# A change to a kernel

A Trainium2 kernel in raw Bass. Each change is traced through the code before it is run; then its result is given, and at the end why.

## The inputs

From the reference program:

~~~python
kernel_name = 'mk_adj_ffn_d1_adj_r2_1f863c'
_drawn_inputs = setup_inputs
def setup_inputs(seed: int=0):
    np.random.seed(seed)
    _w = jnp.asarray
    def _rec_inputs():
        import jax
        import jax.numpy as jnp
        _gk = jax.random.key(seed)
        x = -0.0002928 + 1 * jax.random.normal(jax.random.fold_in(_gk, 1), (32, 256, 256), jnp.float32)
        _a = jax.random.bernoulli(jax.random.fold_in(_gk, 2), 0.0625, (256, 256))
        adj = _a.astype(jnp.int32)
        return (x, adj)
    x, adj = _rec_inputs()
    def _L0_gnn_setup():
        import jax, jax.numpy as jnp
        import numpy as np
        D_MODEL = 256
        NUM_HEADS = 8
        D_HEAD = D_MODEL // NUM_HEADS
        B, N = (4, 1024)
        key = jax.random.key(seed)
        ks = jax.random.split(key, 10)
        s = 1.0 / np.sqrt(D_MODEL)
        inp = {'h': jax.random.normal(ks[0], (B, N, D_MODEL), dtype=jnp.float32), 'adj': jax.random.randint(ks[1], (N, N), 0, 2, dtype=jnp.int32), 'Wq': jax.random.uniform(ks[2], (D_MODEL, D_MODEL), jnp.float32, -s, s), 'bq': jax.random.uniform(ks[3], (D_MODEL,), jnp.float32, -s, s), 'Wk': jax.random.uniform(ks[4], (D_MODEL, D_MODEL), jnp.float32, -s, s), 'bk': jax.random.uniform(ks[5], (D_MODEL,), jnp.float32, -s, s), 'Wv': jax.random.uniform(ks[6], (D_MODEL, D_MODEL), jnp.float32, -s, s), 'bv': jax.random.uniform(ks[7], (D_MODEL,), jnp.float32, -s, s), 'Wo': jax.random.uniform(ks[8], (D_MODEL, D_MODEL), jnp.float32, -s, s), 'bo': jax.random.uniform(ks[9], (D_MODEL,), jnp.float32, -s, s)}
        return inp
    _L0_gnn_all = _L0_gnn_setup()
    _L0_gnn_in = {k: v for k, v in _L0_gnn_all.items() if k in ('Wq', 'bq', 'Wk', 'bk', 'Wv', 'bv', 'Wo', 'bo')}
    del _L0_gnn_all
    def _L0_ffn_setup():
        import jax, jax.numpy as jnp
        import numpy as np
        NEXPERTS = 16
        key = jax.random.key(seed)
        k1, k2, k3, k4 = jax.random.split(key, 4)
        B, S, D = (4, 1024, 256)
        E, Sets, F = (16, 4, 32)
        scale = 0.02
        return {'x': jax.random.normal(k1, (B, S, D), dtype=jnp.float32), 'controller': jax.random.normal(k2, (D, E, Sets), dtype=jnp.float32) * scale, 'f1': jax.random.normal(k3, (D, E, Sets, F), dtype=jnp.float32) * scale, 'f2': jax.random.normal(k4, (E, Sets, F, D), dtype=jnp.float32) * scale}
    _L0_ffn_all = _L0_ffn_setup()
    _L0_ffn_in = {k: v for k, v in _L0_ffn_all.items() if k in ('controller', 'f1', 'f2')}
    del _L0_ffn_all
    return {'x': x, 'adj': adj, 'L0_gnn_Wq': _L0_gnn_in['Wq'], 'L0_gnn_bq': _L0_gnn_in['bq'], 'L0_gnn_Wk': _L0_gnn_in['Wk'], 'L0_gnn_bk': _L0_gnn_in['bk'], 'L0_gnn_Wv': _L0_gnn_in['Wv'], 'L0_gnn_bv': _L0_gnn_in['bv'], 'L0_gnn_Wo': _L0_gnn_in['Wo'], 'L0_gnn_bo': _L0_gnn_in['bo'], 'L0_ffn_controller': _L0_ffn_in['controller'], 'L0_ffn_f1': _L0_ffn_in['f1'], 'L0_ffn_f2': _L0_ffn_in['f2']}
def setup_inputs(seed=0):
    import zlib
    import numpy as np
    out = dict(_drawn_inputs(seed))
    spreads = {}
    factors = {'L0_gnn_bq': 28.886, 'L0_gnn_bk': 64.0, 'L0_gnn_bv': 2.804}
    for name, (base, spread) in spreads.items():
        noise = np.random.default_rng([zlib.crc32(name.encode()), seed]).standard_normal(out[name].shape)
        drawn = base * np.exp(spread * noise) if base else spread * noise
        out[name] = jnp.asarray(drawn.astype(out[name].dtype))
    for name, factor in factors.items():
        out[name] = (out[name] * factor).astype(out[name].dtype)
    return out
~~~

## The kernel

This version passes the check below. Parts that the changes do not touch are left out, as marked.

~~~python
from contextlib import ExitStack
import numpy as np
# ... lines 3 to 8 stand in the diff
ACT = mybir.ActivationFunctionType
AX = mybir.AxisListType
P = 128
HEADS = 8
EPS = 1e-5
MASKED = -3.0e38
T = 16
def gnn_moe_kernel(nc, x, adj, Wq, bq, Wk, bk, Wv, bv, Wo, bo, controller, f1, f2, out):
    B, N, D = x.shape
    DH = D // HEADS
    KT = D // P
    QT = N // P
    G = HEADS * DH // P
    HPG = P // DH
    PAIRS = HEADS // 2
    SCALE = float(1.0 / np.sqrt(DH))
    TILES = B * N // P
    ES = controller.shape[1] * controller.shape[2]
    F = f1.shape[3]
    CT = 16
    CHUNKS = TILES // CT
    UT = 4
    UNITS = CT // UT
    GPT = P // T
    CG = CT * GPT
# ... lines 34 to 40 left out
    def by_expert(c, tile):
        first = c * CG + GPT * tile
        rows = slice(first, first + GPT) if isinstance(c, int) else bass.ds(first, GPT)
        return scratch[rows, :].rearrange("(c two) (e d) -> (two e) c d", two=2, d=D)
    xt = x.rearrange("b (t p) d -> p (b t) d", p=P)
    ot = out.rearrange("b (t p) d -> p (b t) d", p=P)
    with ExitStack() as ctx:
        def sb(name, shape, dt=F32):
            return ctx.enter_context(nc.sbuf_tensor(name, shape, dt))
        def sem(name):
            return ctx.enter_context(nc.semaphore(name))
        X1 = sb("X1", [P, TILES, D])
        f1s = sb("f1s", [P, KT, ES, F])
        f2s = sb("f2s", [P, QUADS, D])
        ctl = sb("ctl", [P, KT, 2, ES])
        tie = sb("tie", [P, 1, T])
        ident = sb("ident", [P, P])
# ... lines 58 to 113 stand in the diff
        Ob = bank[6]
        M = (bank[7], bank[3])
        w_in = sem("w_in")
        ffn_in = sem("ffn_in")
        x_in = [sem("x_in0"), sem("x_in1")]
        consts = sem("consts")
        zeroed = sem("zeroed")
        setup_dve = sem("setup_dve")
        wt_ready = sem("wt_ready")
        wt_saved = sem("wt_saved")
        dve_chain = sem("dve_chain")
        act_chain = sem("act_chain")
        ln_done = sem("ln_done")
        bo_added = sem("bo_added")
# ... lines 128 to 133 stand in the diff
        exp_done = sem("exp_done")
        pt_ready = sem("pt_ready")
        pt_dve = sem("pt_dve")
# ... lines 137 to 139 left out
        rbc_ready, rbc_saved = sem("rbc_ready"), sem("rbc_saved")
        onorm_done = sem("onorm_done")
        wo_ready = sem("wo_ready")
        res_done = sem("res_done")
# ... lines 144 to 161 left out
        def wait(eng, s, value):
            if isinstance(value, int) and value <= 0:
                return
            eng.wait_ge(s, value)
        def batches(eng, body):
            body(0, 0, False)
            body(1, 1, False)
            with eng.Fori(1, B // 2 - 1) as i:
                for par in range(2):
# ... lines 171 to 176 stand in the diff
            t, k = divmod(m, 2)
            tile = u * UT + t
            src = bank[4 + (8 * u + m) % 3][:, :].rearrange("p (g e) -> p g e", e=ES)
            return copy(XS[:, k, :, GPT * tile:GPT * tile + GPT].rearrange("p e g -> p g e"), src)
        def one_hot_block(half, j):
            r = slice(32 * j, 32 * j + 32)
            return (permBD[r, half, :, j, :],
                    bank[3][r, half * 2 * P:(half + 1) * 2 * P].rearrange("p (t e) -> p t e", t=2))
        def inner_block(q, j):
            r = slice(32 * j, 32 * j + 32)
# ... lines 187 to 204 stand in the diff
            sp.dma_start(f2s[:, :, :], f2.rearrange("e s f d -> (e s f) d").rearrange("(q p) d -> p q d", p=P))\
              .then_inc(ffn_in, 16)
            def move(c, q):
                n = c * QUADS + q
                wait(sp, st_dve, n + 1)
                wait(sp, st_act, n + 1)
                for j in range(4):
                    sp.dma_start(by_group(c, q, j), stage[32 * j:32 * j + 32, q % 2, :, :]).then_inc(moved[q % 2], 16)
            def gather(c, tile):
                if tile < 2:
                    for m in moved:
                        wait(sp, m, (c + 1) * (QUADS // 2) * 64)
                else:
                    wait(sp, sc_ready, c * (CT // 2) + tile // 2)
                sp.dma_start(XR[:, tile % 2, :, :], by_expert(c, tile)).then_inc(gathered[tile % 2], 16)
            def store(c, s):
                n = c * (CT // 2) + s
                wait(sp, fin_done, n + 1)
                tiles = slice(2 * n, 2 * n + 2) if isinstance(n, int) else bass.ds(n * 2, 2)
                sp.dma_start(ot[:, tiles, :], X1[:, tiles, :]).then_inc(out_done, 16)
            with sp.Fori(0, CHUNKS) as c:
                for q in range(QUADS):
                    move(c, q)
                for s in range(CT // 2):
# ... lines 229 to 232 left out
                store(c, CT // 2 - 1)
            sp.wait_ge(out_done, CHUNKS * (CT // 2) * 16)
        @block.gpsimd
        def _(pool):
            nc.gpsimd.memset(ident[:, :], 0.0).then_inc(consts, 1)
            nc.gpsimd.memset(identb[:, :], 0.0).then_inc(consts, 1)
            pool.wait_ge(consts, 2)
# ... lines 240 to 246 stand in the diff
            values = np.linspace(0.0, 1e-6, T).astype(np.float32)
            for t in range(T):
                nc.gpsimd.memset(tie[:, 0, t:t + 1], float(values[t])).then_inc(zeroed, 1)
# ... lines 250 to 256 stand in the diff
                n = c * UNITS + u
                wait(pool, perm_done, n + 1)
                wait(pool, sc_ready, (c - 1) * (CT // 2) + 2 * u + 2)
                nc.gpsimd.tensor_tensor(permT[:, u * UT * P:(u + 1) * UT * P], one[:, u % 2, :], one[:, u % 2, :],
                                        ALU.mult).then_inc(kept, 1)
            for u in range(UNITS):
                keep(0, u)
            with pool.Fori(1, CHUNKS) as c:
                for u in range(UNITS):
                    keep(c, u)
        @block.tensor
        def _(pe):
# ... lines 269 to 287 stand in the diff
                for g in range(G):
                    for k in range(KT):
                        last = nc.tensor.matmul(m[:, g * N:g * N + N], WT[:, w, k, g * P:g * P + P], hT[:, k, :],
                                                start=(k == 0), stop=(k == KT - 1))
# ... lines 292 to 321 stand in the diff
                    o = h - 2
                    bb, o = (b, o) if o >= 0 else (prev(b), o + 8)
                    if o % 4 == 3:
# ... lines 325 to 327 left out
                    for k in range(QT):
                        for t in range(QT):
                            last = nc.tensor.transpose(PTb[h % 2][:, k * N + t * P:k * N + t * P + P],
                                                       Ps[:, pr % 2, t, h % 2, k * P:k * P + P], ident[:, :])
                    last.then_inc(pt_ready, 1)
            def pv(b, par, g):
                wait(pe, pt_dve, b * 6 + 3 * g + 3)
                wait(pe, pt_act, b * 2 + g + 1)
                if g == 0:
                    wait(pe, onorm_done, b)
                    wait(pe, v_saved, b + 1)
                for k in range(QT):
                    for j in range(HPG):
                        h = g * HPG + j
                        last = nc.tensor.matmul(Ob[32 * j:32 * j + 32, g * N:g * N + N],
                                                Vs[:, par, k, h * DH:h * DH + DH], PTs[:, h, k * N:k * N + N],
                                                start=(k == 0), stop=(k == QT - 1))
                last.then_inc(pv_ready, 1)
# ... lines 346 to 352 stand in the diff
                                                   rexp[:, t, g * P:g * P + P], ident[:, :])
                last.then_inc(rbc_ready, 1)
            def o_project(b):
                wait(pe, onorm_done, b + 1)
                wait(pe, rbc_saved, b + 1)
                for t in range(QT):
                    for g in range(G):
                        last = nc.tensor.matmul(M[0][:, t * D:t * D + D], OT[:, g, t * P:t * P + P], WT[:, 3, g, :],
                                                start=(g == 0), stop=(g == G - 1))
                last.then_inc(wo_ready, 1)
# ... lines 363 to 390 stand in the diff
            pv(B - 1, 1, 1)
# ... lines 392 to 398 stand in the diff
                for k in range(KT):
                    for t in range(UT):
                        last = nc.tensor.transpose(bank[k][:, t * P:t * P + P],
                                                   h2[:, par, t, k * P:k * P + P], ident[:, :])
                last.then_inc(h2T_ready, 1)
            def logits(n):
                wait(pe, h2T_saved, n + 1)
                wait(pe, perm_done, n)
                for k in range(KT):
                    last = nc.tensor.matmul(bank[2][:, :], ctl[:, k, :, :], h2T[:, k, :],
                                            start=(k == 0), stop=(k == KT - 1))
# ... lines 410 to 418 left out
            def select(c, u, t):
# ... lines 420 to 423 left out
                for k in range(KT):
# ... lines 425 to 431 left out
                    nc.tensor.matmul(bank[4 + m % 3][:, :], h2[:, u % 2, t, k * P:k * P + P],
                                     permBD[:, half, t % 2, :, :], start=True, stop=True).then_inc(sel_ready, 1)
# ... lines 434 to 455 left out
            def scatter(c, s):
# ... lines 457 to 461 left out
                for tt in range(2):
                    wait(pe, gathered[tt], (n + 1) * 16)
                    for j in range(4):
                        pr = (2 * s + tt) * 4 + j
# ... lines 466 to 506 left out
            for s in range(CT // 2):
                scatter(CHUNKS - 1, s)
        @block.scalar
        def _(act):
            for t, b in ((bqs, bq), (bks, bk)):
                act.dma_start(t[:, :], b.rearrange("(g p) -> p g", p=P), allow_slow_non_contiguous=True).then_inc(w_in, 16)
            act.dma_start(bvb[:, :, :], bv.partition_broadcast(P).unsqueeze(1).broadcast_to([P, 2, D])).then_inc(w_in, 16)
            act.dma_start(bob[:, :, :], bo.partition_broadcast(P).unsqueeze(1).broadcast_to([P, 2, D])).then_inc(w_in, 16)
            act.wait_ge(w_in, 16 * 9)
# ... lines 516 to 541 stand in the diff
                else:
                    wait(act, pt_ready, b * 8 + 2 * (pr - 2) + 2)
                if pr == 0:
                    wait(act, rexp_done, b)
                for t in range(QT):
                    wait(act, max_done, b * 8 + 2 * pr + t + 1)
                    for h in range(2):
                        last = nc.scalar.activation(Ps[:, pr % 2, t, h, :], S[(2 * pr + t) % 3][:, h * N:h * N + N],
                                                    ACT.Exp, bias=nmax[:, pr % 2, t, h:h + 1],
                                                    accum_out=sums[:, 2 * pr + h, t:t + 1])
                    last.then_inc(exp_done, 1)
            def save_pt(b, h):
                wait(act, pt_ready, b * 8 + h + 1)
                wait(act, pv_ready, 2 * b + h // 4 - 1)
# ... lines 556 to 581 stand in the diff
            def save_h2T(n):
                wait(act, h2T_ready, n + 1)
                wait(act, perm_done, n)
                for k in range(KT):
                    last = nc.scalar.copy(h2T[:, k, :], bank[k][:, :])
                last.then_inc(h2T_saved, 1)
            def save_one_hot(n, half):
                wait(act, pbt_ready, n + 1)
                wait(act, sel_ready, n * 8 - 4 + 4 * half)
                for j in (0, 1):
                    last = nc.scalar.copy(*one_hot_block(half, j))
                last.then_inc(pbd_act, 1)
            def save_selected(c, u, m):
                wait(act, sel_ready, (c * UNITS + u) * 8 + m + 1)
                copy_selected(nc.scalar.copy, u, m).then_inc(sel_act, 1)
# ... lines 597 to 608 left out
            def experts(c):
                def save_inner(q):
                    wait(act, in_ready, c * QUADS + q + 1)
                    wait(act, f2_ready, (c * QUADS + q) * 2 - 2)
                    for j in (0, 1):
                        dst, src = inner_block(q, j)
                        last = nc.scalar.activation(dst, src, ACT.Relu)
                    last.then_inc(in_act, 1)
                save_inner(0)
                for q in range(QUADS):
                    if q + 1 < QUADS:
                        save_inner(q + 1)
# ... lines 621 to 627 stand in the diff
            for u in range(UNITS):
                unit(0, u, True)
            experts(0)
            with act.Fori(1, CHUNKS - 1) as c:
# ... lines 632 to 638 left out
        def _(dve):
            chain = [0, 0]
            def link(ins):
                chain[1] += 1
                ins.then_inc(dve_chain, 1)
                dve.wait_ge(dve_chain, chain[0] + chain[1])
            dve.wait_ge(w_in, 16 * 9)
            link(nc.vector.tensor_scalar(adjf, adjs, 0, None, ALU.not_equal))
            link(nc.vector.tensor_reduce(nanv[:, 0, :], adjf, AX.X, ALU.max))
            link(nc.vector.reciprocal(nanv[:, 1, :], nanv[:, 0, :]))
            link(nc.vector.tensor_tensor(nanv[:, 1, :], nanv[:, 1, :], nanv[:, 0, :], ALU.mult))
# ... lines 650 to 684 stand in the diff
                                                   root[:, 1, t:t + 1], ALU.subtract, ALU.mult)
                last.then_inc(ln_done, 1)
            def save_v(b, par):
# ... lines 688 to 700 stand in the diff
                nc.vector.tensor_copy(PTs[:, h, :], PTb[h % 2][:, :]).then_inc(pt_dve, 1)
            def reciprocals(b):
                wait(dve, exp_done, b * 8 + 8)
                link(nc.vector.reciprocal(rsum[:, :, :], sums[:, :, :]))
                for t in range(QT):
                    last = nc.vector.tensor_scalar(
                        rexp[:, t, :].rearrange("p (h d) -> p h d", h=HEADS),
                        rsum[:, :, t:t + 1].broadcast_to([P, HEADS, DH]), nanv[:, 1, t:t + 1], None, ALU.mult)
                last.then_inc(rexp_done, 1)
# ... lines 710 to 771 stand in the diff
                wait(dve, sel_ready, n * 8 - 8)
                for t in range(UT):
                    tile = n * UT + t
                    if isinstance(n, int):
                        mean, r = mv2[:, tile, 0:1], root[:, 1, tile:tile + 1]
                    else:
                        mean = mv2[:, bass.ds(tile, 1), 0:1].rearrange("p a b -> p (a b)")
                        r = root[:, 1, bass.ds(tile, 1)]
                    last = nc.vector.tensor_scalar(h2[:, par, t, :], xtile(tile), mean, r, ALU.subtract, ALU.mult)
                last.then_inc(h2_done, 1)
            def one_hot(n, par):
                wait(dve, log_ready, n + 1)
                link(nc.vector.tensor_tensor(LT.rearrange("p (g t) -> p g t", t=T),
                                             bank[2][:, :].rearrange("p (g t) -> p g t", t=T),
# ... lines 786 to 805 left out
            def finish(c, s):
                n = c * (CT // 2) + s
                wait(dve, sc_ready, n + 1)
                xb = X1[:, 2 * n:2 * n + 2, :] if isinstance(n, int) else X1[:, bass.ds(n * 2, 2), :]
# ... lines 810 to 830 left out
            def experts(c):
                def save_inner(q):
                    wait(dve, in_ready, c * QUADS + q + 1)
                    wait(dve, f2_ready, (c * QUADS + q) * 2 - 2)
                    for j in (2, 3):
                        dst, src = inner_block(q, j)
                        last = nc.vector.tensor_scalar(dst, src, 0.0, None, ALU.max)
                    last.then_inc(in_dve, 1)
                save_inner(0)
                for q in range(QUADS):
                    if q + 1 < QUADS:
                        save_inner(q + 1)
# ... lines 843 to 849 stand in the diff
            save_one_hot(0, 0)
            save_one_hot(0, 1)
# ... lines 852 to 854 left out
            with dve.Fori(1, CHUNKS - 1) as c:
# ... lines 856 to 861 left out
            for s in range(CT // 2):
# ... lines 863 to 866 left out
def kernel(**inputs):
# ... lines 868 to 875 left out
    shape = inputs['x'].shape
# ... lines 877 to 880 left out
~~~

## The check

Each version is built for the chip and then run in the instruction-level simulator with its race detector on. The run must end, and the outputs must be finite and agree with the reference within bounds. A version can fail by a data race, a semaphore race, a deadlock, NaN or inf, wrong values, a read of memory that it has not written, or a refusal by the build. The simulator fills memory that was never written with NaN and refuses most reads of bytes that still belong to an earlier tile.

## Change 1, to the kernel above

~~~diff
--- before.py
+++ after.py
@@ -3,6 +3,7 @@
 import concourse.bass as bass
 from concourse import mybir
 F32 = mybir.dt.float32
+F32R = mybir.dt.float32r
 BF16 = mybir.dt.bfloat16
 I32 = mybir.dt.int32
 ALU = mybir.AluOpType
@@ -58,56 +59,54 @@
         identb = sb("identb", [P, P], BF16)
         stats = sb("stats", [P, 2, 6])
         mv = sb("mv", [P, QT, 2])
+        newt = sb("newt", [P, 1])
         mvr = sb("mvr", [P, QT, 2])
         mv2 = sb("mv2", [P, TILES, 2])
         root = sb("root", [P, 4, TILES])
         gmax = sb("gmax", [P, UT * GPT])
-        region = sb("region", [P, KT * ES * CG])
-        at = [0]
-        def part(*shape):
-            n = int(np.prod(shape))
-            v = region[:, at[0]:at[0] + n]
-            at[0] += n
-            names = "abcd"[:len(shape)]
-            if len(shape) > 1:
-                v = v.rearrange(f"p ({' '.join(names)}) -> p {' '.join(names)}",
-                                **{k: s for k, s in zip(names, shape)})
+        bqs = sb("bqs", [P, G])
+        bks = sb("bks", [P, G])
+        nmax = sb("nmax", [P, 2, QT, 2])
+        sums = sb("sums", [P, HEADS, QT])
+        rsum = sb("rsum", [P, HEADS, QT])
+        nanv = sb("nanv", [P, 2, QT])
+        floor = (nc.sbuf_base + 31) // 32 * 32
+        at = [floor]
+        def place(name, shape, dt=F32):
+            v = nc.alloc_sbuf_tensor_at(name, shape, dt, offset=at[0])
+            at[0] += int(np.prod(shape[1:])) * (2 if dt == BF16 else 4)
             return v
-        KPad = part(2, G, HPG, N)
-        PTs = part(HEADS, QT * N)
-        Ps = part(2, QT, 2, N)
-        WT = part(4, KT, D)
-        QTs = part(2, G, N)
-        Vs = part(2, QT, D)
-        hT = part(KT, N)
-        rexp = part(QT, D)
-        rbc = part(G, N)
-        bqs = part(G)
-        bks = part(G)
-        nmax = part(2, QT, 2)
-        sums = part(HEADS, QT)
-        rsum = part(HEADS, QT)
-        nanv = part(2, QT)
-        assert at[0] <= KT * ES * CG
-        XS = region[:, :].rearrange("p (k e g) -> p k e g", k=KT, e=ES)
-        h2 = sb("work", [P, 2, UT, D])
-        hn = h2[:, 0, 0:QT, :]
-        OT = h2[:, 0, 2:2 + G, :]
-        wtmp = h2[:, 1, :, :]
-        wtmp2 = h2[:, 0, :, :]
-        h2T = sb("h2T", [P, KT, UT * P])
+        parts = place("parts", [P, 4, G, N], F32R)
+        stack = place("stack", [P, 2, HPG, 2, G * N], F32R)
+        PTs = place("PTs", [P, HEADS, QT * N])
+        Ps = place("Ps", [P, 2, QT, 2, N])
+        WT = place("WT", [P, 4, KT, D])
+        Vs = place("Vs", [P, 2, QT, D])
+        hT = place("hT", [P, KT, N])
+        rexp = place("rexp", [P, QT, D])
+        rbc = place("rbc", [P, G, N])
+        hn = place("hn", [P, QT, D])
+        OT = place("OT", [P, G, N])
+        bvb = place("bvb", [P, 2, D])
+        bob = place("bob", [P, 2, D])
+        maskb = place("maskb", [P, QT, 2, N], BF16)
+        attention_end = at[0]
+        wtmp = PTs[:, 0:4, :].rearrange("p h (a d) -> p (h a) d", a=2)
+        adjs = PTs[:, 4, :].bitcast(I32).rearrange("p (t k) -> p t k", t=QT)
+        adjf = PTs[:, 5, :].rearrange("p (t k) -> p t k", t=QT)
+        at[0] = floor
+        XS = place("XS", [P, KT, ES, CG])
+        h2 = place("h2", [P, 2, UT, D])
+        h2T = place("h2T", [P, KT, UT * P])
         LT = h2T[:, 0, :]
-        one = sb("one", [P, 2, UT * P])
-        permT = sb("permT", [P, CT * P])
-        permBD = sb("permBD", [P, 2, 2, 4, P])
-        innerBD = sb("innerBD", [P, 2, 4, 4, 32])
-        stage = sb("stage", [P, 2, 4, D])
+        permT = place("permT", [P, CT * P])
+        stage = place("stage", [P, 2, 4, D])
         XR = stage
-        bvb = stage[:, 0, 0:2, :]
-        bob = stage[:, 0, 2:4, :]
-        maskb = stage[:, 1, 0:2, :].bitcast(BF16).rearrange("p a (b k) -> p a b k", b=2)
-        adjs = permT[:, 0:QT * N].bitcast(I32).rearrange("p (t k) -> p t k", t=QT)
-        adjf = permT[:, 512:512 + QT * N].rearrange("p (t k) -> p t k", t=QT)
+        assert at[0] >= attention_end
+        one = place("one", [P, 2, UT * P])
+        permBD = place("permBD", [P, 2, 2, 4, P])
+        innerBD = place("innerBD", [P, 2, 4, 4, 32])
+        assert at[0] <= nc.sbuf_usable_end
         bank = [ctx.enter_context(nc.psum_tensor(f"bank{i}", [P, 512], F32)) for i in range(8)]
         S = bank[0:3]
         PTb = bank[4:6]
@@ -128,6 +127,8 @@
         hT_ready, hT_saved = sem("hT_ready"), sem("hT_saved")
         q_ready, q_saved = sem("q_ready"), sem("q_saved")
         k_ready, k_saved = sem("k_ready"), sem("k_saved")
+        q_high, k_high = sem("q_high"), sem("k_high")
+        stacked = [[sem("stacked00"), sem("stacked01")], [sem("stacked10"), sem("stacked11")]]
         v_ready, v_saved = sem("v_ready"), sem("v_saved")
         s_ready = sem("s_ready")
         max_done = sem("max_done")
@@ -171,6 +172,8 @@
                     body(i * 2 + par, par, False)
             body(B - 2, 0, False)
             body(B - 1, 1, True)
+        def xbatch(v, b):
+            return v[:, b * QT:b * QT + QT, :] if isinstance(b, int) else v[:, bass.ds(b * QT, QT), :]
         def prev(b):
             return b - 1
         def copy_selected(copy, u, m):
@@ -187,18 +190,31 @@
             return innerBD[r, q % 2, :, j, :], bank[q % 2][r, 0:CG].rearrange("p (g i) -> p g i", g=4)
         @block.sync
         def _(sp):
-            for k, W in enumerate((Wq, Wk)):
+            for k, W in enumerate((Wq, Wk, Wv, Wo)):
                 sp.dma_start(wtmp[:, 2 * k:2 * k + 2, :], W.rearrange("(t p) i -> p t i", p=P)).then_inc(w_in, 16)
-            for k, W in enumerate((Wv, Wo)):
-                sp.dma_start(wtmp2[:, 2 * k:2 * k + 2, :], W.rearrange("(t p) i -> p t i", p=P)).then_inc(w_in, 16)
             sp.dma_start(adjs, adj.rearrange("(t p) k -> p t k", p=P)).then_inc(w_in, 16)
-            sp.dma_start(X1[:, 0:QT, :], xt[:, 0:QT, :]).then_inc(x_in[0], 16)
-            sp.dma_start(X1[:, QT:2 * QT, :], xt[:, QT:2 * QT, :]).then_inc(x_in[1], 16)
-            with sp.Fori(1, B // 2) as i:
+            def load_x(b, par):
+                wait(sp, x_in[par], (b - par) * 8)
+                sp.dma_start(xbatch(X1, b), xbatch(xt, b)).then_inc(x_in[par], 16)
+            def stack_parts(b, par):
+                wait(sp, q_saved, b + 1)
+                wait(sp, k_saved, b + 1)
+                for j in range(HPG):
+                    src = parts[32 * j:32 * j + 32, :, :, :].rearrange("p s g n -> p s (g n)")
+                    for r, chosen in enumerate((slice(0, 3, 2), slice(0, 4, 3), slice(1, 3, 1), slice(1, 4, 2))):
+                        sp.dma_start(stack[32 * r:32 * r + 32, par, j, :, :].bitcast(F32), src[:, chosen, :].bitcast(F32))\
+                            .then_inc(stacked[par][j // 2], 16)
+            for b in range(4):
+                load_x(b, b % 2)
+            stack_parts(0, 0)
+            stack_parts(1, 1)
+            with sp.Fori(1, B // 2 - 1) as i:
                 for par in range(2):
-                    sp.wait_ge(x_in[par], i * 16)
-                    b = i * 2 + par
-                    sp.dma_start(X1[:, bass.ds(b * QT, QT), :], xt[:, bass.ds(b * QT, QT), :]).then_inc(x_in[par], 16)
+                    load_x(i * 2 + (2 + par), par)
+                for par in range(2):
+                    stack_parts(i * 2 + par, par)
+            stack_parts(B - 2, 0)
+            stack_parts(B - 1, 1)
             sp.dma_start(f1s[:, :, :, :], f1.rearrange("(t p) e s f -> p t (e s) f", p=P)).then_inc(ffn_in, 16)
             for half in range(2):
                 sp.dma_start(ctl[:, :, half, :], controller.rearrange("(t p) e s -> p t (e s)", p=P)).then_inc(ffn_in, 16)
@@ -240,7 +256,6 @@
             for m in (ident, identb):
                 nc.gpsimd.affine_select(out=m[:, :], in_=m[:, :], compare_op=ALU.not_equal, fill=1.0, base=0,
                                         pattern=[[-1, P]], channel_multiplier=1).then_inc(consts, 1)
-            nc.gpsimd.memset(KPad, 0.0).then_inc(zeroed, 1)
             nc.gpsimd.memset(permBD[:, :, :, :, :], 0.0).then_inc(zeroed, 1)
             nc.gpsimd.memset(innerBD[:, :, :, :, :], 0.0).then_inc(zeroed, 1)
             nc.gpsimd.memset(one[:, :, :], 0.0).then_inc(zeroed, 1)
@@ -250,7 +265,7 @@
             pool.wait_ge(w_in, 16 * 9)
             def add_bo(b, par, last):
                 wait(pool, ln_done, b + 1)
-                xb = X1[:, bass.ds(b * QT, QT), :] if not isinstance(b, int) else X1[:, b * QT:b * QT + QT, :]
+                xb = xbatch(X1, b)
                 nc.gpsimd.tensor_tensor(xb, xb, bob[:, :, :], ALU.add).then_inc(bo_added, 1)
             batches(pool, add_bo)
             def keep(c, u):
@@ -269,19 +284,21 @@
             pe.wait_ge(consts, 4)
             pe.wait_ge(w_in, 16 * 9)
             for k in range(4):
-                src = wtmp if k < 2 else wtmp2
                 for ob in range(KT):
                     for ib in range(KT):
                         last = nc.tensor.transpose(bank[k][:, ib * D + ob * P:ib * D + ob * P + P],
-                                                   src[:, 2 * (k % 2) + ob, ib * P:ib * P + P], ident[:, :])
+                                                   wtmp[:, 2 * k + ob, ib * P:ib * P + P], ident[:, :])
                 last.then_inc(wt_ready, 1)
             pe.wait_ge(wt_saved, 4)
             def h_transpose(b):
                 wait(pe, ln_done, b + 1)
-                wait(pe, v_saved, b)
+                if isinstance(b, int) and b < 3:
+                    wait(pe, hT_saved, b)
+                else:
+                    wait(pe, res_done, b - 2)
                 for t in range(QT):
                     for k in range(KT):
-                        last = nc.tensor.transpose(M[1][:, k * N + t * P:k * N + t * P + P],
+                        last = nc.tensor.transpose(M[0][:, k * N + t * P:k * N + t * P + P],
                                                    hn[:, t, k * P:k * P + P], ident[:, :])
                 last.then_inc(hT_ready, 1)
             def project(w, m, ready):
@@ -292,30 +309,32 @@
                 last.then_inc(ready, 1)
             def q_project(b):
                 wait(pe, hT_saved, b + 1)
+                wait(pe, v_saved, b)
                 project(0, M[1], q_ready)
             def k_project(b):
-                wait(pe, res_done, b - 1)
-                project(1, M[0], k_ready)
+                wait(pe, q_saved, b + 1)
+                project(1, M[1], k_ready)
             def v_project(b):
-                wait(pe, q_saved, b + 1)
+                wait(pe, k_saved, b + 1)
                 for t in range(QT):
                     for k in range(KT):
                         last = nc.tensor.matmul(M[1][:, t * D:t * D + D], hT[:, k, t * P:t * P + P], WT[:, 2, k, :],
                                                 start=(k == 0), stop=(k == KT - 1))
                 last.then_inc(v_ready, 1)
             def scores(b, par, pr):
-                g, j = divmod(2 * pr, HPG)
-                if pr == 0:
-                    wait(pe, q_saved, b + 1)
-                    wait(pe, k_saved, b + 1)
+                if pr < 2:
+                    wait(pe, stacked[par][pr], 128 * (b // 2 + 1) if isinstance(b, int) else (b - par) * 64 + 128)
                 for t in range(QT):
                     n = 2 * pr + t
                     before = n - 3 if n > 2 else (-2, -1, -3)[n]
                     wait(pe, exp_done, b * 8 + before + 1)
                     s = S[n % 3]
                     nc.tensor.matmul(s[:, :], identb[:, :], maskb[:, t, :, :], start=True, stop=False)
-                    nc.tensor.matmul(s[:, :], QTs[:, par, g, t * P:t * P + P], KPad[:, par, g, j:j + 2, :],
-                                     start=False, stop=True).then_inc(s_ready, 1)
+                    for h in range(2):
+                        g, j = divmod(2 * pr + h, HPG)
+                        last = nc.tensor.matmul(s[:, h * N:h * N + N], stack[:, par, j, 0, g * N + t * P:g * N + t * P + P],
+                                                stack[:, par, j, 1, g * N:g * N + N], start=False, stop=(h == 1))
+                    last.then_inc(s_ready, 1)
             def p_transpose(b, par, pr):
                 wait(pe, exp_done, b * 8 + 2 * pr + 2)
                 for h in (2 * pr, 2 * pr + 1):
@@ -346,7 +365,9 @@
             def r_transpose(b, last):
                 wait(pe, rexp_done, b + 1)
                 if not last:
-                    wait(pe, k_saved, b + 2)
+                    wait(pe, hT_saved, b + 3)
+                else:
+                    wait(pe, res_done, b)
                 for g in range(G):
                     for t in range(QT):
                         last = nc.tensor.transpose(M[0][:, g * N + t * P:g * N + t * P + P],
@@ -363,28 +384,32 @@
             h_transpose(0)
             q_project(0)
             k_project(0)
+            v_project(0)
+            h_transpose(1)
             def batch(b, par, last):
                 first = isinstance(b, int) and b == 0
+                late = isinstance(b, int) and b >= B - 2
                 scores(b, par, 0)
-                v_project(b)
+                if not last:
+                    q_project(b + 1)
                 if not first:
                     pv(prev(b), 1 - par, 1)
                 scores(b, par, 1)
                 if not first:
-                    r_transpose(prev(b), False)
+                    r_transpose(prev(b), last)
                 p_transpose(b, par, 0)
+                if not last:
+                    k_project(b + 1)
                 scores(b, par, 2)
-                if not last:
-                    h_transpose(b + 1)
+                if not first:
+                    o_project(prev(b))
                 p_transpose(b, par, 1)
-                if not first:
-                    o_project(prev(b))
                 scores(b, par, 3)
                 if not last:
-                    q_project(b + 1)
+                    v_project(b + 1)
+                if not late:
+                    h_transpose(b + 2)
                 p_transpose(b, par, 2)
-                if not last:
-                    k_project(b + 1)
                 pv(b, par, 0)
                 p_transpose(b, par, 3)
             batches(pe, batch)
@@ -392,7 +417,7 @@
             r_transpose(B - 1, True)
             o_project(B - 1)
             pe.wait_ge(ffn_in, 16 * 4)
-            pe.wait_ge(zeroed, 4 + T)
+            pe.wait_ge(zeroed, 3 + T)
             pe.wait_ge(res_done, B)
             def unit_transpose(n, par):
                 wait(pe, h2_done, n + 1)
@@ -516,26 +541,26 @@
             nc.scalar.mul(bqs[:, :], bqs[:, :], SCALE).then_inc(act_chain, 1)
             for k in range(4):
                 act.wait_ge(wt_ready, k + 1)
-                nc.scalar.copy(WT[:, k, :, :], bank[k][:, :]).then_inc(wt_saved, 1)
+                nc.scalar.mul(WT[:, k, :, :], bank[k][:, :], SCALE if k == 0 else 1.0).then_inc(wt_saved, 1)
             act.wait_ge(act_chain, 1)
-            act.wait_ge(zeroed, 1)
             def save_hT(b):
                 wait(act, hT_ready, b + 1)
-                nc.scalar.copy(hT, M[1][:, :]).then_inc(hT_saved, 1)
+                nc.scalar.copy(hT[:, :, :], M[0][:, :]).then_inc(hT_saved, 1)
+            def save_high(b, par, which, ready, bias, done):
+                wait(act, ready, b + 1)
+                if which == 0:
+                    for h in range(2):
+                        wait(act, stacked[1 - par][h], stacked_before(b, par))
+                for g in range(G):
+                    last = nc.scalar.activation(parts[:, 2 * which, g, :], M[1][:, g * N:g * N + N], ACT.Identity,
+                                                bias=bias[:, g:g + 1])
+                last.then_inc(done, 1)
+            def stacked_before(b, par):
+                return 128 * ((b + 1) // 2) if isinstance(b, int) else (b + par) * 64
             def save_q(b, par):
-                wait(act, q_ready, b + 1)
-                for g in range(G):
-                    last = nc.scalar.activation(QTs[:, par, g, :], M[1][:, g * N:g * N + N], ACT.Identity,
-                                                bias=bqs[:, g:g + 1], scale=SCALE)
-                last.then_inc(q_saved, 1)
+                save_high(b, par, 0, q_ready, bqs, q_high)
             def save_k(b, par):
-                wait(act, k_ready, b + 1)
-                for g in range(G):
-                    for j in range(HPG):
-                        r = slice(32 * j, 32 * j + 32)
-                        last = nc.scalar.activation(KPad[r, par, g, j, :], M[0][r, g * N:g * N + N], ACT.Identity,
-                                                    bias=bks[r, g:g + 1])
-                last.then_inc(k_saved, 1)
+                save_high(b, par, 1, k_ready, bks, k_high)
             def exps(b, pr):
                 if pr < 2:
                     wait(act, pt_ready, b * 8 + 4 * (pr // 2) + 2 * pr - 2)
@@ -556,26 +581,29 @@
                 nc.scalar.copy(PTs[:, h, :], PTb[h % 2][:, :]).then_inc(pt_act, 1)
             def save_rbc(b):
                 wait(act, rbc_ready, b + 1)
-                nc.scalar.copy(rbc, M[0][:, :]).then_inc(rbc_saved, 1)
+                nc.scalar.copy(rbc[:, :, :], M[0][:, :]).then_inc(rbc_saved, 1)
             save_hT(0)
             save_q(0, 0)
             save_k(0, 0)
+            save_hT(1)
             def batch(b, par, last):
                 first = isinstance(b, int) and b == 0
                 if not first:
                     save_pt(prev(b), 7)
+                late = isinstance(b, int) and b >= B - 2
                 exps(b, 0)
+                if not last:
+                    save_q(b + 1, 1 - par)
                 exps(b, 1)
                 if not first:
                     save_rbc(prev(b))
+                if not last:
+                    save_k(b + 1, 1 - par)
                 exps(b, 2)
-                if not last:
-                    save_hT(b + 1)
                 save_pt(b, 3)
                 exps(b, 3)
-                if not last:
-                    save_q(b + 1, 1 - par)
-                    save_k(b + 1, 1 - par)
+                if not late:
+                    save_hT(b + 2)
             batches(act, batch)
             save_pt(B - 1, 7)
             save_rbc(B - 1)
@@ -621,7 +649,7 @@
                     wait(act, f2_ready, (c * QUADS + q) * 2 + 2)
                     wait(act, moved[q % 2], (c * (QUADS // 2) + q // 2) * 64)
                     nc.scalar.copy(stage[:, q % 2, 2:4, :], bank[5 + 2 * (q % 2)][:, :]).then_inc(st_act, 1)
-            act.wait_ge(zeroed, 4 + T)
+            act.wait_ge(zeroed, 3 + T)
             save_h2T(0)
             save_one_hot(0, 0)
             save_one_hot(0, 1)
@@ -650,35 +678,46 @@
             for h in range(2):
                 last = nc.vector.tensor_scalar(maskb[:, :, h, :], adjf, 0.0, MASKED, ALU.is_equal, ALU.mult)
             last.then_inc(setup_dve, 1)
-            dve.wait_ge(wt_ready, 4)
-            def statistics(tile, dst):
-                nc.vector.memset(root[:, 3, 0:1], 0.0)
-                for t in range(QT):
-                    last = nc.vector.bn_stats(stats[:, t, :], tile(t))
-                link(last)
-                nc.vector.memset(root[:, 3, 0:1], 0.0)
-                for t in range(QT):
-                    last = nc.vector.bn_aggr(dst(t), stats[:, t, :])
-                return last
+            def mark(ins):
+                chain[1] += 1
+                ins.then_inc(dve_chain, 1)
+            def chain_wait():
+                dve.wait_ge(dve_chain, chain[0] + chain[1])
+            def root_step(i, n, variance):
+                X, Y, A, C = (root[:, j, 0:n] for j in range(4))
+                if i == 0:
+                    return nc.vector.tensor_scalar(X, variance, EPS, None, ALU.add)
+                if i == 1:
+                    return nc.vector.tensor_scalar(Y.bitcast(I32), X.bitcast(I32), -0.5, float(0x5f3759df),
+                                                   ALU.mult, ALU.add)
+                if i % 3 == 2:
+                    return nc.vector.scalar_tensor_tensor(A, Y, -0.5, Y, ALU.mult, ALU.mult)
+                if i % 3 == 0:
+                    return nc.vector.tensor_tensor(C, A, X, ALU.mult)
+                return nc.vector.scalar_tensor_tensor(Y, C, 1.5, Y, ALU.add, ALU.mult)
+            ROOT_STEPS = 11
             def inverse_root(n, variance):
-                X, Y, A, C = (root[:, i, 0:n] for i in range(4))
-                link(nc.vector.tensor_scalar(X, variance, EPS, None, ALU.add))
-                link(nc.vector.tensor_scalar(Y.bitcast(I32), X.bitcast(I32), -0.5, float(0x5f3759df),
-                                             ALU.mult, ALU.add))
-                for _ in range(3):
-                    link(nc.vector.scalar_tensor_tensor(A, Y, -0.5, Y, ALU.mult, ALU.mult))
-                    link(nc.vector.tensor_tensor(C, A, X, ALU.mult))
-                    link(nc.vector.scalar_tensor_tensor(Y, C, 1.5, Y, ALU.add, ALU.mult))
-            ROOT_LINKS = 11
+                for i in range(ROOT_STEPS):
+                    link(root_step(i, n, variance))
             def xtile(i):
                 return X1[:, i, :] if isinstance(i, int) else X1[:, bass.ds(i, 1), :].rearrange("p o d -> p (o d)")
-            def xbatch(b):
-                return X1[:, b * QT:b * QT + QT, :] if isinstance(b, int) else X1[:, bass.ds(b * QT, QT), :]
-            def layer_norm(b, par):
+            def sums_of(b, par):
                 wait(dve, x_in[par], (b // 2) * 16 + 16 if isinstance(b, int) else (b - par) * 8 + 16)
-                link(statistics(lambda t: xtile(b * QT + t), lambda t: mv[:, t, :]))
-                inverse_root(QT, mv[:, :, 1])
+                nc.vector.memset(newt[:, :], 0.0)
+                for t in range(QT):
+                    last = nc.vector.bn_stats(stats[:, t, :], xtile(b * QT + t))
+                mark(last)
+            def mean_variance(dst):
+                chain_wait()
+                nc.vector.memset(newt[:, :], 0.0)
+                for t in range(QT):
+                    last = nc.vector.bn_aggr(dst[:, t, :], stats[:, t, :])
+                mark(last)
+            def step(i):
+                chain_wait()
+                mark(root_step(i, QT, mv[:, :, 1]))
             def apply_norm(b):
+                chain_wait()
                 wait(dve, hT_ready, b)
                 for t in range(QT):
                     last = nc.vector.tensor_scalar(hn[:, t, :], xtile(b * QT + t), mv[:, t, 0:1],
@@ -688,13 +727,27 @@
                 wait(dve, v_ready, b + 1)
                 nc.vector.tensor_tensor(Vs[:, par, :, :], M[1][:, :].rearrange("p (t d) -> p t d", t=QT), bvb[:, :, :],
                                         ALU.add).then_inc(v_saved, 1)
-            def maxima(b, pr):
-                for t in range(QT):
-                    n = 2 * pr + t
-                    wait(dve, s_ready, b * 8 + n + 1)
-                    wait(dve, exp_done, b * 8 + n - 3)
-                    nc.vector.tensor_reduce(nmax[:, pr % 2, t, :], S[n % 3][:, :].rearrange("p (h k) -> p h k", h=2),
-                                            AX.X, ALU.max, negate=True).then_inc(max_done, 1)
+            def save_low(b, which, high, bias, done, between):
+                wait(dve, high, b + 1)
+                for g in range(G):
+                    last = nc.vector.scalar_tensor_tensor(parts[:, 2 * which + 1, g, :], M[1][:, g * N:g * N + N],
+                                                          bias[:, g:g + 1], parts[:, 2 * which, g, :].bitcast(F32),
+                                                          ALU.add, ALU.subtract)
+                    if g == 0:
+                        between()
+                last.then_inc(done, 1)
+            def nothing():
+                pass
+            def save_q(b, between=nothing):
+                save_low(b, 0, q_high, bqs, q_saved, between)
+            def save_k(b, between=nothing):
+                save_low(b, 1, k_high, bks, k_saved, between)
+            def maximum(b, pr, t):
+                n = 2 * pr + t
+                wait(dve, s_ready, b * 8 + n + 1)
+                wait(dve, exp_done, b * 8 + n - 3)
+                nc.vector.tensor_reduce(nmax[:, pr % 2, t, :], S[n % 3][:, :].rearrange("p (h k) -> p h k", h=2),
+                                        AX.X, ALU.max, negate=True).then_inc(max_done, 1)
             def save_pt(b, h):
                 wait(dve, pt_ready, b * 8 + h + 1)
                 wait(dve, pv_ready, 2 * b + h // 4 - 1)
@@ -710,62 +763,106 @@
             def normalise(b):
                 wait(dve, rbc_saved, b + 1)
                 wait(dve, pv_ready, 2 * b + 2)
-                nc.vector.tensor_tensor(OT, Ob[:, :].rearrange("p (g q) -> p g q", g=G), rbc, ALU.mult)\
+                nc.vector.tensor_tensor(OT[:, :, :], Ob[:, :].rearrange("p (g q) -> p g q", g=G), rbc[:, :, :],
+                                        ALU.mult)\
                     .then_inc(onorm_done, 1)
             def residual(b):
                 wait(dve, wo_ready, b + 1)
                 wait(dve, bo_added, b + 1)
-                xb = xbatch(b)
+                xb = xbatch(X1, b)
                 nc.vector.tensor_tensor(xb, xb, M[0][:, :].rearrange("p (t d) -> p t d", t=QT), ALU.add)\
                     .then_inc(res_done, 1)
+            def sums_of_result(b):
                 wait(dve, res_done, b + 1)
-                link(statistics(lambda t: xtile(b * QT + t), lambda t: mvr[:, t, :]))
+                nc.vector.memset(newt[:, :], 0.0)
+                for t in range(QT):
+                    last = nc.vector.bn_stats(stats[:, t, :], xtile(b * QT + t))
+                mark(last)
+            def keep_statistics(b):
+                chain_wait()
                 tiles = slice(b * QT, b * QT + QT) if isinstance(b, int) else bass.ds(b * QT, QT)
                 nc.vector.tensor_copy(mv2[:, tiles, :], mvr[:, :, :])
-            layer_norm(0, 0)
-            apply_norm(0)
-            layer_norm(1, 1)
-            apply_norm(1)
+            for b in range(2):
+                sums_of(b, b % 2)
+                mean_variance(mv)
+                for i in range(ROOT_STEPS):
+                    step(i)
+                apply_norm(b)
+                if b == 0:
+                    save_q(0)
+                    save_k(0)
+                    save_v(0, 0)
             before = chain[1]
-            FRONT = 2 + ROOT_LINKS
+            FRONT = 2 + ROOT_STEPS
             BACK = 3
-            LINKS = FRONT + BACK
+            MARKS = FRONT + BACK
             def batch(b, par, last):
                 first = isinstance(b, int) and b == 0
                 late = isinstance(b, int) and b >= B - 2
-                chain[0], chain[1] = (before if first else b * LINKS + (before - BACK)), 0
+                def norm_step(i):
+                    if not late:
+                        step(i)
+                chain[0], chain[1] = (before if first else b * MARKS + (before - BACK)), 0
                 if last:
                     chain[0] -= FRONT
                 if not first:
                     save_pt(prev(b), 6)
                     reciprocals(prev(b))
-                maxima(b, 0)
-                save_v(b, par)
-                maxima(b, 1)
+                if not late:
+                    sums_of(b + 2, par)
+                maximum(b, 0, 0)
+                if not late:
+                    mean_variance(mv)
+                maximum(b, 0, 1)
+                norm_step(0)
+                if not last:
+                    save_q(b + 1, lambda: norm_step(1))
+                norm_step(2)
+                maximum(b, 1, 0)
+                norm_step(3)
+                maximum(b, 1, 1)
+                norm_step(4)
+                save_pt(b, 0)
+                norm_step(5)
+                save_pt(b, 1)
+                norm_step(6)
                 if not first:
                     normalise(prev(b))
-                save_pt(b, 0)
-                save_pt(b, 1)
-                maxima(b, 2)
+                norm_step(7)
+                if not last:
+                    save_k(b + 1, lambda: norm_step(8))
+                norm_step(9)
+                maximum(b, 2, 0)
+                norm_step(10)
+                maximum(b, 2, 1)
                 save_pt(b, 2)
-                if not first:
-                    residual(prev(b))
-                maxima(b, 3)
-                if not late:
-                    layer_norm(b + 2, par)
-                save_pt(b, 4)
-                save_pt(b, 5)
                 if not late:
                     apply_norm(b + 2)
+                if not first:
+                    residual(prev(b))
+                maximum(b, 3, 0)
+                if not first:
+                    sums_of_result(prev(b))
+                maximum(b, 3, 1)
+                if not first:
+                    mean_variance(mvr)
+                if not last:
+                    save_v(b + 1, 1 - par)
+                save_pt(b, 4)
+                if not first:
+                    keep_statistics(prev(b))
+                save_pt(b, 5)
             batches(dve, batch)
             chain[0], chain[1] = chain[0] + chain[1], 0
             save_pt(B - 1, 6)
             reciprocals(B - 1)
             normalise(B - 1)
             residual(B - 1)
-            nc.vector.memset(rsum[:, :, :], 0.0).then_inc(dve_chain, 1)
-            chain[1] += 1
-            dve.wait_ge(dve_chain, chain[0] + chain[1])
+            sums_of_result(B - 1)
+            mean_variance(mvr)
+            keep_statistics(B - 1)
+            mark(nc.vector.memset(rsum[:, :, :], 0.0))
+            chain_wait()
             inverse_root(TILES, mv2[:, :, 1])
             base = chain[0] + chain[1]
             def norm_unit(n, par):
@@ -843,7 +940,7 @@
                     wait(dve, f2_ready, (c * QUADS + q) * 2 + 1)
                     wait(dve, moved[q % 2], (c * (QUADS // 2) + q // 2) * 64)
                     nc.vector.tensor_copy(stage[:, q % 2, 0:2, :], bank[4 + 2 * (q % 2)][:, :]).then_inc(st_dve, 1)
-            dve.wait_ge(zeroed, 4 + T)
+            dve.wait_ge(zeroed, 3 + T)
             chain[0], chain[1] = base, 0
             norm_unit(0, 0)
             one_hot(0, 0)
~~~

### Trace

1. The diff, in its order.
- `F32R` is added.
- `region` and its aliases go. `newt`, `bqs`, `bks`, `nmax`, `sums`, `rsum`, `nanv` become their own tensors. Two overlaid layouts start at `floor`: attention and FFN.
- Semaphores `q_high`, `k_high` and four `stacked` are new. `xbatch` moves.
- SP loads all weights into `wtmp` (inside `PTs`), runs `load_x`, and builds `stack` from `parts` by DMA.
- Pool loses the `KPad` memset. PE moves hT to `M[0]` and q, k, v to `M[1]`, reorders the batch and uses F32R scores.
- ACT folds SCALE into `WT[0]` and writes high parts. DVE writes low parts and spreads the norm steps. `zeroed` becomes 3 + T.

2. Space, in bytes per partition.
- Attention: parts 8192, stack 32768, PTs 16384, Ps 8192, WT 8192, Vs 4096, and eight of 2048 (hT, rexp, rbc, hn, OT, bvb, bob, maskb). The sum is 94208.
- FFN: XS 65536, h2 8192, h2T 4096, permT 8192, stage 8192, also 94208. `assert at[0] >= attention_end` holds with equality.
- `one`, `permBD`, `innerBD` add 16384, giving 110592, the same as the old `region` plus work buffers.
- Ordinary tensors: X1 65536, f1s 16384, f2s 16384 (QUADS 16), ctl 1024, tie 64, ident 512, identb 256. Small ones rounded to 32 come to 2080. Total 102240.
- Together 212832 against about 208 KiB. That leaves almost nothing. Any starting base of the allocator is not printed, so this is tight but fits on what is shown.

3. Can an early write hit an overlaid buffer? Pool clears `permBD`, `innerBD` and `one` at the start. They lie above byte 94208 of the placed area, clear of attention. `wtmp` is PTs heads 0..3, and adjs and adjf are heads 4 and 5. The first `save_pt(0, 0)` waits `pt_ready`, which PE raises after the weight transposes. Heads 4 and 5 are read and rewritten by DVE itself, with its `dve_chain` waits on later DVE instructions in between.

4. FFN over attention. h2 covers WT, last read by `o_project(B - 1)`. DVE writes h2 after `residual(B - 1)`, which waited `wo_ready`. h2T covers Vs, and ACT writes it after `h2T_ready`, behind every PE `pv`. Stage covers bob, whose last Pool read is ordered by `wait(dve, bo_added, b + 1)`. parts is read by DMA, whose full counts PE waits for in `scores`. The overlay is ordered.

5. `stack` contents. `chosen` gives (0,2), (0,3), (1,2), (1,3): qh·kh, qh·kl, ql·kh, ql·kl over 4×32 rows. A 128-row contraction gives (qh+ql)(kh+kl). `save_low` computes (M + bias) − high, with one PSUM input and one SBUF input. SCALE sits in `WT[0]` and in `bqs`, so `save_high` rightly has no scale. Head 2pr+h gives g, j, and the columns g*N match the flattened `(g n)`.

6. `stacked` counts. Each batch issues 16 DMAs, 8 per semaphore, 128 increments. PE waits 128 for b=0 and 1, 128(i+1) for b=2i+par, and 2048 for b=30 and 31. Can a later DMA meet the wait? The next DMAs of the same parity need `k_saved` for b+2, whose projection PE issues after `scores(b)`. So only the right ones count.

7. Overwrites of parts and stack. `save_high` for q at b waits batch b−1: b=1 gives `stacked[0]` ≥ 128, b=2 gives `stacked[1]` ≥ 128, and in loop form (b+par)*64 gives 128i or 128(i+1). The k part follows it on ACT, and the low parts follow `q_high`/`k_high`. Stack of b is written after `k_saved` b+1, while PE's `scores(b-2)` precede `k_project(b)`. MATMULs complete in program order by the Trainium skill's TensorE page, so stack is free.

8. `load_x`: b=2,3 wait 16. In the loop b=2i+2+par waits 16(i+1), with i=1..14 reaching b=31. `stack_parts` covers 0, 1, 2..29, 30, 31. Every batch is covered once.

9. Bank 3. `q_project(b)` waits `v_saved` b, `k_project` waits `q_saved`, `v_project` waits `k_saved`, and `save_v` waits `v_ready`. ACT reads before DVE through `q_high`. No two engines meet in the bank.

10. Bank 7. `h_transpose(1)` and `(2)` wait `hT_saved` 1 and 2. `h_transpose(3)` waits `res_done` 1, which is residual(0) in batch 1. `r_transpose(b-1)` waits `hT_saved` b+2, met from the previous batch. In batch 31 it waits `res_done` 30, from residual(29) in batch 30. The tail waits 31. hT itself is overwritten only after PE's `v_project(b+1)`. The bank is ordered.

11. A cycle? Middle batch:
- DVE handles maxima 0 and q low. PE issues `q_project(b+1)` right after scores 0, and ACT saves q high after exps 0.
- PE does pv, scores 1, r_transpose, p_transpose 0. DVE takes maxima 1 and PT 0, 1, then normalise, after ACT's exps 1 and `save_rbc`.
- PE issues `k_project` before scores 2; DVE takes k low before maxima 2. `o_project` needs `onorm_done`, already given.
- p_transpose 1 needs PT 0, 1. `apply_norm` and residual precede PE's `h_transpose(b+2)`. scores 3 needs exp 5 of the batch, given by exps 2.
- p_transpose 2 needs heads 2 and 3, saved by DVE and ACT. Heads 4 and 5 free the last one.

All waits point backwards. In setup, DVE saves q, k, v of batch 0 before `apply_norm(1)`, matching PE, so there is no hang.

12. `dve_chain`. FRONT is 1+1+11 = 13; BACK is one link and two marks = 3. Batch 0 adds 13, so batch 1 starts at before+13 = 16+before−3. Batch 30 starts at 480+before−3 and adds 3. Batch 31: 496+before−3−13 = 480+before. These are exact.

13. Chained data. Steps 0..10 run X, Y, then A, C, Y three times, each behind `chain_wait`. `save_low`'s `between` steps touch only root. stats is reused for the result after `mean_variance(mv)` has been waited for. mvr is read behind `chain_wait`, and mv2 is covered by the final mark on the in-order queue.

14. `zeroed`: three memsets plus T give 3+T at all three waits. The dropped `wt_ready` wait on DVE guarded hn against `wtmp2`; hn is now apart. maskb reaches PE through `ln_done`, later on the same DVE queue.

15. Legality of F32R. ACT and DVE write parts as F32R. The DMA bitcasts both sides to F32, so no cast is asked of SP; the Trainium skill's DMA page allows casts only from GpSimd. The matmuls read F32R on both operands, 256 columns each, into the bank started by the bf16 mask. Both halves have their bits set by it, so they add. Whether a builder rule objects to a DMA between rounding and matmul, the Trainium skill does not say.

16. Weighing. No race, cycle or miscount is found. The riskiest new access is the DMA-built `stack`, closed by `wait(pe, stacked[par][pr], ...)` and by ACT's `stacked_before` wait. What remains is the tight space margin and the F32R rule. The forecast is that the version passes.

Verdict before the run: it passes the check (chance of passing: 80 in 100).

### Result

The version passed the check.

## Why change 1 passed

A near version deadlocked:

~~~text
DeadlockException: Deadlock detected!
simulate(): machine quiescent with 37 timeline(s) still parked — deadlock:
  core 0 I-104: parked on SemWait { wait: SyncWait { sync_type: semaphore, id: 116, ant_name: Some("q_saved"), wait_mode: sem_ge_imm, wait_value: Some(2), wait_reg: None }, receive_overhead_ns: 0 }
  core 0 I-1067: parked on SemWait { wait: SyncWait { sync_type: semaphore, id: 121, ant_name: Some("stacked00"), wait_mode: sem_ge_imm, wait_value: Some(256), wait_reg: None }, receive_overhead_ns: 29 }
[cut]
~~~

From that version to this one:

~~~diff
--- before.py
+++ after.py
@@ -296,5 +296,5 @@
                     wait(pe, hT_saved, b)
                 else:
-                    wait(pe, rbc_saved, b - 2)
+                    wait(pe, res_done, b - 2)
                 for t in range(QT):
                     for k in range(KT):
@@ -324,5 +324,5 @@
             def scores(b, par, pr):
                 if pr < 2:
-                    wait(pe, stacked[par][pr], 256 * (b // 2 + 1) if isinstance(b, int) else (b - par) * 128 + 256)
+                    wait(pe, stacked[par][pr], 128 * (b // 2 + 1) if isinstance(b, int) else (b - par) * 64 + 128)
                 for t in range(QT):
                     n = 2 * pr + t
@@ -334,5 +334,5 @@
                         g, j = divmod(2 * pr + h, HPG)
                         last = nc.tensor.matmul(s[:, h * N:h * N + N], stack[:, par, j, 0, g * N + t * P:g * N + t * P + P],
-                                                stack[:, par, j, 1, g * N:g * N + N], start=False, stop=True)
+                                                stack[:, par, j, 1, g * N:g * N + N], start=False, stop=(h == 1))
                     last.then_inc(s_ready, 1)
             def p_transpose(b, par, pr):
@@ -367,4 +367,6 @@
                 if not last:
                     wait(pe, hT_saved, b + 3)
+                else:
+                    wait(pe, res_done, b)
                 for g in range(G):
                     for t in range(QT):
@@ -555,5 +557,5 @@
                 last.then_inc(done, 1)
             def stacked_before(b, par):
-                return 256 * ((b + 1) // 2) if isinstance(b, int) else (b + par) * 128
+                return 128 * ((b + 1) // 2) if isinstance(b, int) else (b + par) * 64
             def save_q(b, par):
                 save_high(b, par, 0, q_ready, bqs, q_high)
~~~

The easiest place to break is the count that guards the DMA-built `stack`. `stack_parts` runs `for j in range(HPG)` over four choices `r`, so it issues 16 DMAs. `stacked[par][j // 2]` splits them eight and eight, and each adds 16: every batch gives each semaphore 128. `128 * (b // 2 + 1)` asks exactly that total: 128 for batches 0 and 1, 2048 for 30 and 31.

The near version asked 256 in `scores`. Batch 0 puts only 128 on `stacked00`, and the next DMAs on it belong to batch 2. The message shows I-1067 parked on `stacked00` at 256, likely PE's `scores(0, 0, 0)`: ACT's `save_high` for batch 1 first needs `q_ready`, which PE issues only after those scores. I-104 waits for `q_saved` at 2, likely SP in `stack_parts(1, 1)`; `q_project(1)` never comes.

`stacked_before` held the same doubled count, so ACT would have stuck next (not run). The deciding count comes from the code. The Trainium skill's DMA page adds that only a DMA's full 16 means its data has landed.

The trace in hindsight. Step 6 decided it: 16 DMAs, 8 per semaphore, 128 a batch, recounted from `stack_parts`. Step 7 gives ACT's matching 128, 128i and 128(i+1). Step 10 covers the bank 7 waits on `res_done`, and step 12's chain bases, 480+before for batch 31 included, recount exactly.

Step 11's claims that `p_transpose` needs earlier saved heads rest partly on left-out lines. The result settles for the checker the two doubts kept open: the tight space margin of step 2, whose starting base was not printed, and the F32R operands after a bitcast DMA of step 15. It does not settle the second for the chip.

To carry over. When a change makes DMAs inside nested loops feed a split array of semaphores, count the DMAs that reach each semaphore per batch, times 16, and compare with every wait on it, the consumer's and the one guarding reuse of the source.
